# A change to a kernel

A Trainium2 kernel in raw Bass for eight cores. Each change is traced through the code before it is run; then its result is given, and at the end why.

## The inputs

From the reference program:

~~~python
kernel_name = 'mk_recurrent_d1_jaxref_1024_1e9bef'
~~~

The reference program's inputs, by name, type and shape, before any split over the cores:

~~~text
L0_attn_x: float32 [16, 2048, 1024]
L0_attn_Wq: float32 [1024, 1024]
L0_attn_Wk: float32 [1024, 1024]
L0_attn_Wv: float32 [1024, 2048]
L0_attn_Wg: float32 [1024, 2048]
L0_attn_Wo: float32 [2048, 1024]
L0_attn_gn_weight: float32 [512]
L0_ffn_w_gate: int32 [3072, 1024]
L0_ffn_w_up: int32 [3072, 1024]
L0_ffn_w_down: int32 [1024, 3072]
~~~

## The kernel

This version passes the check below. Parts that the changes do not touch are left out, as marked.

~~~python
import numpy as np
import ml_dtypes
import concourse.bass as bass
import concourse.mybir as mybir
from concourse.bass_utils import run_bass_kernel_spmd
BF = ml_dtypes.bfloat16
F32 = mybir.dt.float32
BF16 = mybir.dt.bfloat16
I32 = mybir.dt.int32
AF = mybir.ActivationFunctionType
ALU = mybir.AluOpType
NCORE = 8
SEQ = 2
T = 2048
D = 1024
H = 4
DV = 512
KC = D // 128
HID = 3072
HM = HID // 128
NB = 4
NCH = 16
EPS = 1e-5
Q127 = 1.0 / 127.0
SQRT2 = 1.4142135623730951
MAGIC = float(0x5F3759DF)
GAMMAS = [1.0 - 2.0 ** (-5.0 - h) for h in range(H)]
GC = [g ** 128 for g in GAMMAS]
class Sem:
    def __init__(self, nc, name):
        self.h = nc.alloc_semaphore(name)
        self.n = 0
class Lane:
    def __init__(self):
        self.q = []
        self.seen = {}
    def wait(self, *toks):
        for tok in toks:
            if tok is None:
                continue
            sem, v = tok
            if v <= 0 or self.seen.get(sem, 0) >= v:
                continue
            self.seen[sem] = v
            self.q.append((None, sem, v))
    def do(self, fn, sem=None, k=1):
        self.q.append((fn, sem, k))
        if sem is None:
            return None
        sem.n += k
        return (sem, sem.n)
    def replay(self, eng):
        for fn, sem, k in self.q:
            if fn is None:
                eng.wait_ge(sem.h, k)
            else:
                ins = fn(eng)
                if sem is not None:
                    ins.then_inc(sem.h, k)
def _host_consts():
    f = np.arange(128, dtype=np.float64)
    inv_freq = 1.0 / (10000.0 ** (2.0 * f / 256.0))
    ang = np.outer(inv_freq, np.arange(T, dtype=np.float64))
    cosb = np.cos(ang).astype(BF)
    sinb = np.sin(ang).astype(BF)
    j = np.arange(128)
    idm = np.zeros((128, 256), dtype=np.float64)
    idm[:, 0:128] = np.eye(128)
    idm[:, 128:256] = (j[None, :] >= j[:, None])
    sml = np.zeros((128, 8), dtype=np.float64)
    for h in range(H):
        sml[:, h] = GAMMAS[h] ** (127.0 - j)
        c = GAMMAS[h] ** (j + 1.0) / 16.0
        sml[:, 4 + h] = 1024.0 * EPS / (c * c)
    return cosb, sinb, idm.astype(BF), sml.astype(np.float32)
def build_nc():
    nc = bass.Bass("TRN2", target_bir_lowering=False)
    DT = nc.dram_tensor
    x_d = DT("x", [SEQ * T, D], F32, kind="ExternalInput")
    wq_d = DT("wq", [H, 128, 2048], F32, kind="ExternalInput")
    wk_d = DT("wk", [H, 128, 2048], F32, kind="ExternalInput")
    wv_d = DT("wv", [H, 128, 4096], F32, kind="ExternalInput")
    wg_d = DT("wgt", [H, 128, 4096], F32, kind="ExternalInput")
    wo_d = DT("wo", [128, 16 * D], F32, kind="ExternalInput")
    gn_d = DT("gn", [128, 4], F32, kind="ExternalInput")
    fgw_d = DT("fgw", [HM, 128, D], I32, kind="ExternalInput")
    fuw_d = DT("fuw", [HM, 128, D], I32, kind="ExternalInput")
    fdw_d = DT("fdw", [128, HM * D], I32, kind="ExternalInput")
    cos_d = DT("cosb", [128, T], BF16, kind="ExternalInput")
    sin_d = DT("sinb", [128, T], BF16, kind="ExternalInput")
    idm_d = DT("idm", [128, 256], BF16, kind="ExternalInput")
    sml_d = DT("sml", [128, 8], F32, kind="ExternalInput")
    wgu_bf = DT("wgu_bf", [HM, 128, 2048], BF16, kind="Internal")
    og_sp = DT("og_sp", [SEQ * NCH, 128, 2048], BF16, kind="Internal")
    out_d = DT("out", [SEQ * T, D], F32, kind="ExternalOutput")
    base = (nc.sbuf_base + 31) // 32 * 32
    room = (nc.sbuf_usable_end - base) // 32 * 32
    nc.alloc_sbuf_tensor("arena", [128, room // 2], BF16)
    pos = [base]
    def at(name, cols, dt, offset):
        return nc.alloc_sbuf_tensor_at(name, [128, cols], dt, offset=offset)
    def take(nbytes):
        o = pos[0]
        pos[0] += (nbytes + 31) // 32 * 32
        assert pos[0] <= base + room, (pos[0], base + room)
        return o
    def new(name, cols, dt):
        return at(name, cols, dt, take(cols * (4 if dt == F32 else 2)))
    cos_sb = new("cos_sb", T, BF16)
    sin_sb = new("sin_sb", T, BF16)
    idm_sb = new("idm_sb", 256, BF16)
    sml_sb = new("sml_sb", 8, F32)
    gn_sb = new("gn_sb", 4, F32)
    ss_sb = new("ss_sb", 4, F32)
    st_sb = new("st_sb", 2 * 12, F32)
    mv_sb = new("mv_sb", 2 * 2, F32)
    nl_sb = new("nl_sb", 2 * 4, F32)
    nr_sb = new("nr_sb", 4 * 4, F32)
    xnT = new("xnT", KC * T, BF16)
    o_wo = take(32768)
    wo_sb = at("wo_sb", 16 * D, BF16, o_wo)
    xa = at("xa", 8 * D, F32, o_wo)
    r1 = take(24576)
    wgu = at("wgu", 6 * 2048, BF16, r1)
    r2 = take(49152)
    wd_sb = at("wd_sb", HM * D, BF16, r2)
    WB = []
# ... lines 128 to 133 left out
    BL = []
# ... lines 135 to 139 left out
    ogl = at("ogl", 2 * 2048, BF16, z1)
# ... lines 141 to 148 left out
    ox = [at("ox0", D, F32, z3), at("ox1", D, F32, z2), at("ox2", D, F32, z2 + 4096)]
    z4 = take(4096)
    g2 = at("g2", D, F32, z4)
    atm = at("atm", 2 * 128, BF16, z4)
    dump = at("dump", 512, BF16, z4 + 512)
    st0 = at("st0", 4 * 12, F32, z4 + 1536)
    mv0 = at("mv0", 4 * 2, F32, z4 + 1536 + 256)
    nl0 = at("nl0", 20, F32, z4 + 1536 + 320)
    sg = new("sg", 3 * 512, BF16)
    xl = new("xl", 2 * D, F32)
    xn = new("xn", 2 * D, BF16)
    ring = [nc.alloc_psum_tensor(f"R{i}", [128, 512], F32) for i in range(4)]
    OA = nc.alloc_psum_tensor("OA", [128, 1024], F32)
    U = nc.alloc_psum_tensor("U", [128, 1024], F32)
    S = {n: Sem(nc, n) for n in (
        "pe act dve poolc const gn wo0 "
        "xl0 xl1 xa0 xa1 xa2 xa3 xa4 xa5 xa6 xa7 ox0 ox1 ox2 st0 st1 st2 "
        "ogs0 ogs1 ogs2 ogs3 kt0 kt1 xt0 xt1 xt2 xt3 ogl0 ogl1 cs0 cs1 cs2 cs3 "
        "wgu0 wgu1 wgu2 wgu3 wgu4 wgu5 wdb wdc pc0 pc1 pc2 pc3 "
        "wqA wkA wvA wgA wqB wkB wvB wgB wqC wkC wvC wgC").split()}
    PE, ACT, DVE, POOL, SP = Lane(), Lane(), Lane(), Lane(), Lane()
    sPE, sACT, sDVE, sPC = S["pe"], S["act"], S["dve"], S["poolc"]
    def dma(lane, sem, out, in_):
        return lane.do(lambda e: e.dma_start(out=out, in_=in_), sem, 16)
    def dma_t(sem, out, in_):
        return SP.do(lambda e: e.dma_start_transpose(out=out, in_=in_), sem, 16)
    ring_free = [None] * 4
    ring_i = [0]
    free = {"U": None, ("O", 0): None, ("O", 1): None}
    g2_free = [None]
    w_tok = {}
    w_use = [None] * 3
    xn_tok = {}
    xl_tok, xl_free = [None] * 2, [None] * 2
    xn_free = [None] * 2
    blk_free = [dict(q=None, k=None, v=None, g=None) for _ in range(2)]
    rope_tok, v_tok, g_tok = {}, {}, {}
    rope_last = [None]
    ox_tok, ox_free = [None] * 3, [None] * 3
    kt_tok, kt_free = {}, [None] * 2
    eraw_free = [None] * 2
    t_const = [None]
    gn_tok = [None]
    def consts():
        for o_, i_ in ((idm_sb, idm_d), (sml_sb, sml_d)):
            t_const[0] = dma(SP, S["const"], o_[:, :], i_[:, :])
    def gn_load():
        gn_tok[0] = dma(SP, S["gn"], gn_sb[:, :], gn_d[:, :])
    cs_tok = [None] * NB
    def cs_load(n):
        for o_, i_ in ((cos_sb, cos_d), (sin_sb, sin_d)):
            cs_tok[n] = dma(SP, S[f"cs{n}"], o_[:, n * 512:(n + 1) * 512], i_[:, n * 512:(n + 1) * 512])
    def rsqrt16(lane, sem, tok, v, y, a, z):
        lane.wait(tok)
        t = lane.do(lambda e: e.tensor_scalar(out=y.bitcast(I32), in0=v.bitcast(I32), scalar1=-0.5,
                                              scalar2=MAGIC, op0=ALU.mult, op1=ALU.add), sem)
        for p, q, c in ((y, z, -3.0), (z, y, -12.0)):
            lane.wait(t)
            t = lane.do(lambda e, p=p: e.tensor_scalar(out=a, in0=p, scalar1=p, scalar2=v,
                                                       op0=ALU.mult, op1=ALU.mult), sem)
            lane.wait(t)
            t = lane.do(lambda e, p=p, q=q, c=c: e.tensor_scalar(out=q, in0=a, scalar1=c, scalar2=p,
                                                                 op0=ALU.add, op1=ALU.mult), sem)
        return t
    def ln_load(s, t):
        b = t % 2
        SP.wait(xl_free[b])
        row = s * T + t * 128
        xl_tok[b] = dma(SP, S[f"xl{b}"], xl[:, b * D:(b + 1) * D], x_d[row:row + 128, :])
    def ln_norm(s, t):
# ... lines 219 to 232 left out
        t3 = DVE.do(lambda e: e.tensor_scalar(out=xn[:, b * D:(b + 1) * D], in0=xs,
                                              scalar1=mv_sb[:, b * 2:b * 2 + 1],
                                              scalar2=nl_sb[:, b * 4 + 1:b * 4 + 2],
                                              op0=ALU.subtract, op1=ALU.mult), sDVE)
        xl_free[b] = t3
        return t3
    xa_tok, xa_free = [None] * 8, [None] * 8
    xn0_free = [None] * 8
    def xa_load(t):
        q = t % 8
        SP.wait(xa_free[q])
        xa_tok[q] = dma(SP, S[f"xa{q}"], xa[:, q * D:(q + 1) * D], x_d[t * 128:(t + 1) * 128, :])
    st_last = [None] * 4
    def ln0_stats(t):
        c = t % 4
        xs = xa[:, (t % 8) * D:(t % 8 + 1) * D]
        DVE.wait(xa_tok[t % 8], st_last[c])
        DVE.do(lambda e: e.bn_stats(out=st0[:, c * 12:c * 12 + 6], in_=xs[:, 0:512]))
        t0 = DVE.do(lambda e: e.bn_stats(out=st0[:, c * 12 + 6:c * 12 + 12], in_=xs[:, 512:1024]), sDVE)
        DVE.wait(t0)
        st_last[c] = DVE.do(lambda e: e.bn_aggr(out=mv0[:, c * 2:c * 2 + 2],
                                                in_=st0[:, c * 12:c * 12 + 12]), sDVE)
    def ln0_chain(c0, m):
        v, y, z, a, nb = (nl0[:, o + c0:o + c0 + m] for o in (0, 4, 8, 12, 16))
        mv = mv0[:, 2 * c0:2 * (c0 + m)].rearrange("p (t w) -> p w t", w=2)
        DVE.wait(st_last[c0 + m - 1])
        t = DVE.do(lambda e: e.tensor_scalar(out=v, in0=mv[:, 1, :], scalar1=256.0, scalar2=256.0 * EPS,
                                             op0=ALU.mult, op1=ALU.add), sDVE)
        DVE.wait(t)
        t = DVE.do(lambda e: e.tensor_scalar(out=y.bitcast(I32), in0=v.bitcast(I32), scalar1=-0.5,
                                             scalar2=MAGIC, op0=ALU.mult, op1=ALU.add), sDVE)
        for p, q, k in ((y, z, -3.0), (z, y, -12.0)):
            DVE.wait(t)
            t = DVE.do(lambda e, p=p: e.tensor_mul(out=a, in0=p, in1=p), sDVE)
            DVE.wait(t)
            t = DVE.do(lambda e: e.tensor_mul(out=a, in0=a, in1=v), sDVE)
            DVE.wait(t)
            t = DVE.do(lambda e, p=p, q=q, k=k: e.scalar_tensor_tensor(out=q, in0=a, scalar=k, in1=p,
                                                                       op0=ALU.add, op1=ALU.mult), sDVE)
        DVE.wait(t)
        return DVE.do(lambda e: e.scalar_tensor_tensor(out=nb, in0=mv[:, 0, :], scalar=-1.0, in1=y,
                                                       op0=ALU.mult, op1=ALU.mult), sDVE)
    def ln0_apply(t, t_chain, act):
        c, b = t % 4, t % 8
        xs = xa[:, b * D:(b + 1) * D]
        dst = xn0[:, b * D:(b + 1) * D]
        if not act:
            DVE.wait(t_chain, xn0_free[b])
            tok = DVE.do(lambda e: e.tensor_scalar(out=dst, in0=xs, scalar1=mv0[:, c * 2:c * 2 + 1],
                                                   scalar2=nl0[:, 4 + c:5 + c],
                                                   op0=ALU.subtract, op1=ALU.mult), sDVE)
        else:
            ACT.wait(t_chain, xn0_free[b])
            tok = ACT.do(lambda e: e.activation(out=dst, in_=xs, func=AF.Identity, scale=nl0[:, 4 + c:5 + c],
                                                bias=nl0[:, 16 + c:17 + c]), sACT)
        xa_free[b] = tok
        st_last[c] = tok
        return tok
    def xnT_tile(t):
        return xnT[:, :].rearrange("p (k t) -> p k t", k=KC)[:, :, t * 128:(t + 1) * 128]
    def ln_trans_pe(t, t_norm):
        r = ring_i[0] % 4
        ring_i[0] += 1
        X = ring[r][:, :].bitcast(BF16)
        PE.wait(t_const[0], t_norm, ring_free[r])
        def tr(e):
            for k in range(KC):
                ins = e.transpose(X[:, k * 128:(k + 1) * 128],
                                  xn0[:, t * D + k * 128:t * D + (k + 1) * 128], idm_sb[:, 0:128])
            return ins
        t_pe = PE.do(tr, sPE)
        xn0_free[t % 8] = t_pe
        ACT.wait(t_pe)
        ring_free[r] = ACT.do(lambda e: e.copy(out=xnT_tile(t), in_=X.rearrange("p (k t) -> p k t", k=KC)), sACT)
        xn_tok[(0, t)] = ring_free[r]
    def ln0_trans(t, t_norm):
        b = t % 8
        SP.wait(t_norm)
        xn_tok[(0, t)] = xn0_free[b] = dma_t(S[f"xt{t % 4}"], xnT_tile(t), xn0[:, b * D:(b + 1) * D])
    def ln_trans(s, t, t_norm, t_room):
        b = t % 2
        SP.wait(t_norm, t_room)
        xn_tok[(s, t)] = xn_free[b] = dma_t(S[f"xt{t % 4}"], xnT_tile(t), xn[:, b * D:(b + 1) * D])
    def group(mm, *toks):
        r = ring_i[0] % 4
        ring_i[0] += 1
        PE.wait(ring_free[r], *toks)
        def go(e):
            for k in range(KC):
                l, m = mm(k)
                ins = e.matmul(ring[r][:, :], l, m, start=(k == 0), stop=(k == KC - 1))
            return ins
        return r, PE.do(go, sPE)
    def g_qk(s, bi, which, d):
        h, n = bi // 4, bi % 4
        wi = (0, 1, 2, 1)[h]
        w = WB[wi][which]
        r, tok = group(lambda k: (w[:, k * 256 + d * 128:k * 256 + (d + 1) * 128],
                                  xnT[:, k * T + n * 512:k * T + (n + 1) * 512]),
                       w_tok[(s, h, which)], *(xn_tok[(s, 4 * n + u)] for u in range(4)))
        e0 = which * 1024 + d * 512
        ACT.wait(tok, eraw_free[which])
        t_ev = ACT.do(lambda e: e.copy(out=eraw[:, e0:e0 + 512], in_=ring[r][:, :]), sACT)
        ring_free[r] = t_ev
        if d == 1:
            rope(s, bi, which, t_ev)
    def rope(s, bi, which, t_ev):
        n, sl = bi % 4, bi % 2
        er = eraw[:, which * 1024:(which + 1) * 1024].rearrange("p (d t) -> p d t", d=2)
        c_ = cos_sb[:, n * 512:(n + 1) * 512].unsqueeze(1).to_broadcast([128, 2, 512])
        s_ = sin_sb[:, n * 512:(n + 1) * 512].unsqueeze(1).to_broadcast([128, 2, 512])
        A3 = ropeA[:, :].rearrange("p (d t) -> p d t", d=2)
        B3 = ropeB[:, :].rearrange("p (d t) -> p d t", d=2)
        dst = BL[sl][which]
        DVE.wait(cs_tok[n], t_ev, rope_last[0])
        DVE.do(lambda e: e.tensor_mul(out=A3, in0=er, in1=c_))
        t1 = DVE.do(lambda e: e.tensor_mul(out=B3, in0=er, in1=s_), sDVE)
        eraw_free[which] = t1
        DVE.wait(t1, blk_free[sl]["q" if which == 0 else "k"])
        DVE.do(lambda e: e.tensor_sub(out=dst[:, 0:512], in0=ropeA[:, 0:512], in1=ropeB[:, 512:1024]))
        rope_tok[(s, bi, which)] = DVE.do(
            lambda e: e.tensor_add(out=dst[:, 512:1024], in0=ropeA[:, 512:1024], in1=ropeB[:, 0:512]), sDVE)
        rope_last[0] = rope_tok[(s, bi, which)]
        if which == 1:
            SP.wait(rope_last[0], kt_free[sl], ox_free[0])
            kt_tok[(s, bi)] = dma_t(S[f"kt{sl}"], ktok[:, sl * 1024:(sl + 1) * 1024].rearrange("p (c t) -> p c t", c=8),
                                    dst[:, :])
    def g_vg(s, bi, which, cc):
        h, n, sl = bi // 4, bi % 4, bi % 2
        wi = (0, 1, 2, 1)[h]
        w = WB[wi][which]
        t0 = n * 512 + cc * 128
        r, tok = group(lambda k: (xnT[:, k * T + t0:k * T + t0 + 128], w[:, k * 512:(k + 1) * 512]),
                       w_tok[(s, h, which)], xn_tok[(s, 4 * n + cc)])
        dst = BL[sl][which][:, cc * 512:(cc + 1) * 512]
        if which == 2:
            ACT.wait(t_const[0], tok, blk_free[sl]["v"])
            t_ev = ACT.do(lambda e: e.activation(out=dst, in_=ring[r][:, :], func=AF.Identity,
                                                 scale=sml_sb[:, h:h + 1]), sACT)
            v_tok[(s, bi, cc)] = t_ev
        else:
            ACT.wait(tok, blk_free[sl]["g"])
            t_ev = ACT.do(lambda e: e.activation(out=dst, in_=ring[r][:, :], func=AF.Silu), sACT)
            g_tok[(s, bi, cc)] = t_ev
        ring_free[r] = t_ev
        if which == 3 and cc == 3:
            w_use[wi] = tok
    def proj(s, bi, g):
        if g < 4:
            g_qk(s, bi, g // 2, g % 2)
        else:
            g_vg(s, bi, 2 if g < 8 else 3, g % 4)
    class Ret:
        def __init__(self, s):
            self.s = s
            self.m, self.u, self.o, self.st, self.sq, self.og, self.r = ({} for _ in range(7))
            self.store = [None] * 4
            self.og_room = ox_free[2]
        def where(self, i):
            h, c = i // 16, i % 16
            bi = h * 4 + c // 4
            return h, c, bi, c % 4, bi % 2
        def scores(self, i):
# ... lines 396 to 398 left out
            ring_i[0] += 1
            PE.wait(rope_tok[(self.s, bi, 0)], rope_tok[(self.s, bi, 1)], ring_free[r])
            def sc(e):
                for d in range(2):
                    o = d * 512 + cc * 128
                    ins = e.matmul(ring[r][:, 0:128], kT[:, o:o + 128], qT[:, o:o + 128],
                                   start=(d == 0), stop=(d == 1))
                return ins
            t_at = PE.do(sc, sPE)
            DVE.wait(t_const[0], t_at, self.o.get(i - 2), g2_free[0])
            a = (i % 2) * 128
            self.m[i] = DVE.do(lambda e: e.scalar_tensor_tensor(
# ... lines 411 to 413 left out
        def upd(self, i):
# ... lines 415 to 418 left out
            b = sl * 1024 + cc * 128
            PE.wait(kt_tok[(self.s, bi)], v_tok[(self.s, bi, cc)], free["U"])
            def um(e):
                for d in range(2):
                    ins = e.matmul(U[:, d * 512:(d + 1) * 512], ktok[:, b + d * 512:b + d * 512 + 128],
                                   vt[:, cc * 512:(cc + 1) * 512], start=True, stop=True)
                return ins
            self.u[i] = PE.do(um, sPE)
            if cc == 3 or c == 14:
                kt_free[sl] = self.u[i]
            DVE.wait(self.u[i], self.o.get(i - 1))
            dst, src = Sb[(c + 1) % 2], Sb[c % 2]
            if c == 0:
                self.st[i + 1] = DVE.do(lambda e: e.tensor_copy(out=dst[:, :], in_=U[:, :]), sDVE)
            else:
                DVE.wait(self.st[i])
                self.st[i + 1] = DVE.do(lambda e: e.scalar_tensor_tensor(
                    out=dst[:, :], in0=src[:, :], scalar=float(GC[h]), in1=U[:, :],
                    op0=ALU.mult, op1=ALU.add), sDVE)
            free["U"] = self.st[i + 1]
        def out(self, i):
# ... lines 440 to 442 left out
            ob = (i % 2) * 512
            PE.wait(self.m[i], v_tok[(self.s, bi, cc)], free["O", i % 2])
            if c > 0:
                PE.wait(self.st[i])
            def om(e):
                ins = e.matmul(OA[:, ob:ob + 512], atm[:, a:a + 128], vt[:, cc * 512:(cc + 1) * 512],
                               start=True, stop=(c == 0))
                if c > 0:
                    for d in range(2):
                        o = d * 512 + cc * 128
                        ins = e.matmul(OA[:, ob:ob + 512], qT[:, o:o + 128],
                                       Sb[c % 2][:, d * 512:(d + 1) * 512], start=False, stop=(d == 1))
                return ins
            self.o[i] = PE.do(om, sPE)
            ACT.wait(self.o[i], self.og.get(i - 4), self.sq.get(i - 1), g2_free[0])
            self.sq[i] = ACT.do(lambda e: e.activation(
                out=dump[:, :], in_=OA[:, ob:ob + 512], func=AF.Square, scale=SQRT2,
                accum_out=ss_sb[:, i % 4:i % 4 + 1]), sACT)
            q = i % 4
            POOL.wait(t_const[0], self.sq[i], self.og.get(i - 4))
            v_ = nr_sb[:, 4 * q:4 * q + 1]
            t = POOL.do(lambda e: e.tensor_scalar(
# ... lines 465 to 473 left out
        def gate(self, i):
            h, c, bi, cc, sl = self.where(i)
            gg = BL[sl][3]
            q = i % 4
            DVE.wait(self.r[i], g_tok[(self.s, bi, cc)], self.store[i % 4], self.og_room)
            b, ob = (i % 4) * 512, (i % 2) * 512
            self.og[i] = DVE.do(lambda e: e.scalar_tensor_tensor(
# ... lines 481 to 483 left out
            if cc == 3:
                blk_free[sl]["g"] = self.og[i]
            SP.wait(self.og[i])
            self.store[i % 4] = dma(SP, S[f"ogs{i % 4}"], og_sp[self.s * NCH + c, :, h * 512:(h + 1) * 512],
                                    og[:, b:b + 512])
        def slot(self, j):
            i, part = j // 3, j % 3
            if part == 0:
                if 0 <= i < 64:
                    self.upd(i)
            elif part == 1:
                if 0 <= i + 1 < 64:
                    self.scores(i + 1)
                if 0 <= i - 1 < 64:
                    self.gate(i - 1)
            else:
                if 0 <= i < 64:
                    self.out(i)
    w_src = ((wq_d, "wq"), (wk_d, "wk"), (wv_d, "wv"), (wg_d, "wg"))
    def w_load(s, h, which, j):
        wi = (0, 1, 2, 1)[h]
        src, p = w_src[which]
        POOL.wait(w_use[wi])
        if (s, h) == (0, 2):
            POOL.wait(*xn0_free)
        w_tok[(s, h, which)] = dma(POOL, S[p + "ABC"[wi]], WB[wi][which][:, j * 1024:(j + 1) * 1024],
                                   src[h, :, j * 1024:(j + 1) * 1024])
    def w_pieces(s, h):
        return [(s, h, w, j) for w in ((2, 0, 1, 3) if (s, h) == (0, 0) else (0, 1, 2, 3)) for j in range(4 if w > 1 else 2)]
    pc_tok = [None] * 4
    def precast(m, up):
        q = m // 6
        pc_tok[q] = dma(POOL, S[f"pc{q}"], wgu_bf[m, :, up * 1024:(up + 1) * 1024], (fgw_d, fuw_d)[up][m, :, :])
    wo_tok = [None]
    def wo_load(k):
        POOL.wait(*xa_free)
        wo_tok[0] = dma(POOL, S["wo0"], wo_sb[:, k * D:(k + 1) * D], wo_d[:, k * D:(k + 1) * D])
    def wo_scale():
        POOL.wait(wo_tok[0], gn_tok[0])
        for k in range(16):
            wo_tok[0] = POOL.do(lambda e, k=k: e.tensor_scalar(
                out=wo_sb[:, k * D:(k + 1) * D], in0=wo_sb[:, k * D:(k + 1) * D],
                scalar1=gn_sb[:, k % 4:k % 4 + 1], scalar2=2.0, op0=ALU.mult, op1=ALU.mult), sPC)
    def wd_load(m):
        up = m // 12
        POOL.wait(w_use[1 + up])
        wd_tok[up] = dma(POOL, S["wdc" if up else "wdb"], wd_sb[:, m * D:(m + 1) * D], fdw_d[:, m * D:(m + 1) * D])
    paced = {}
    def pace(s, first, last, fns):
        for n, f in enumerate(fns):
            paced.setdefault((s, first + n * (last - first + 1) // len(fns)), []).append(f)
    for s_ in range(SEQ):
        for h_, first, last in ((1, 2, 11), (2, 18, 27), (3, 30, 37)):
            pace(s_, first, last, [lambda a=a: w_load(*a) for a in w_pieces(s_, h_)])
        pace(s_, 46, 61, [lambda m=m: wd_load(m) for m in range(12, 24)])
    pieces = [lambda m=m, up=up: precast(m, up) for m in range(HM) for up in range(2)]
# ... lines 540 to 552 left out
    def wgu_load(m):
        q = n_wgu[0] % 6
        n_wgu[0] += 1
        SP.wait(wgu_free[q], pc_tok[m // 6])
        wgu_tok[q] = dma(SP, S[f"wgu{q}"], wgu[:, q * 2048:(q + 1) * 2048], wgu_bf[m, :, :])
    def gate_up(s, b, m, up):
        q = m % 6
        w0 = q * 2048 + up * 1024
        r, tok = group(lambda k: (wgu[:, w0 + k * 128:w0 + (k + 1) * 128],
                                  xnT[:, k * T + b * 512:k * T + (b + 1) * 512]),
                       wgu_tok[q])
        g0 = (m % 3) * 512
        if not up:
            ACT.wait(tok, sg_free[m % 3])
            t_ev = ACT.do(lambda e: e.activation(out=sg[:, g0:g0 + 512], in_=ring[r][:, :],
                                                 func=AF.Silu, scale=Q127), sACT)
            ring_free[r] = t_ev
            h_tok["g", m] = t_ev
        else:
            wgu_free[q] = tok
            DVE.wait(tok, h_tok["g", m], f_last[0])
            if b == 0:
                DVE.wait(*(blk_free[m // 12][w] for w in "qkvg"))
# ... lines 576 to 581 left out
    ogl_tok, ogl_free = [None] * 2, [None] * 2
    def ogl_load(s, t, ret):
        q = t % 2
        SP.wait(ogl_free[q], *ret.store)
        ogl_tok[q] = dma_t(S[f"ogl{q}"], ogl[:, q * 2048:(q + 1) * 2048].rearrange("p (c t) -> p c t", c=16),
                           og_sp[s * NCH + t, :, :])
    def ox_load(s, t):
        q = t % 3
        row = s * T + t * 128
        SP.wait(ox_free[q])
        ox_tok[q] = dma(SP, S[f"ox{q}"], ox[q][:, :], x_d[row:row + 128, :])
    def tile_out(s, b, tt):
        t = b * 4 + tt
        PE.wait(free["U"], wd_tok[0], wd_tok[1])
        n_last = [None]
        def fm(e, k):
            for n in range(2):
                ins = e.matmul(U[:, n * 512:(n + 1) * 512],
                               hT[:, k * 512 + tt * 128:k * 512 + (tt + 1) * 128],
                               wd_sb[:, k * D + n * 512:k * D + (n + 1) * 512],
                               start=(k == 0), stop=(k == HM - 1))
            return ins
        for k in range(HM):
            PE.wait(h_tok[k])
            n_last[0] = PE.do(lambda e, k=k: fm(e, k), sPE if k == HM - 1 else None)
        t_f = n_last[0]
        f_last[0] = t_f
        ACT.wait(t_f, g2_free[0])
        t_g = ACT.do(lambda e: e.activation(out=g2[:, :], in_=U[:, :], func=AF.Silu,
                                            scale=Q127 * Q127), sACT)
        free["U"] = t_g
        PE.wait(ogl_tok[t % 2], wo_tok[0], free["O", 0], free["O", 1])
        def sm(e):
            for k in range(16):
                for n in range(2):
                    ins = e.matmul(OA[:, n * 512:(n + 1) * 512],
                                   ogl[:, (t % 2) * 2048 + k * 128:(t % 2) * 2048 + (k + 1) * 128],
                                   wo_sb[:, k * D + n * 512:k * D + (n + 1) * 512],
                                   start=(k == 0), stop=(k == 15))
            return ins
        t_s = PE.do(sm, sPE)
        ogl_free[t % 2] = t_s
        DVE.wait(t_s, t_g)
        t_m = DVE.do(lambda e: e.tensor_mul(out=g2[:, :], in0=g2[:, :], in1=OA[:, :]), sDVE)
        free["O", 0] = free["O", 1] = t_m
        DVE.wait(t_m, ox_tok[t % 3])
        t_a = DVE.do(lambda e: e.tensor_add(out=ox[t % 3][:, :], in0=ox[t % 3][:, :], in1=g2[:, :]), sDVE)
        g2_free[0] = t_a
        SP.wait(t_a)
        row = s * T + t * 128
        ox_free[t % 3] = dma(SP, S[f"st{t % 3}"], out_d[row:row + 128, :], ox[t % 3][:, :])
        return t_f, t_s
    def warm(n):
        PE.wait(t_const[0])
        for _ in range(n):
            PE.do(lambda e: e.matmul(ring[3][:, 0:256], idm_sb[:, 0:128], idm_sb[:, :], start=True, stop=True))
    def order(s):
        qk, v, g = (0, 1, 2, 3), (4, 5, 6, 7), (8, 9, 10, 11)
        if s:
            return [(bi, x) for bi in range(16) for x in qk + v + g]
        first = [(0, v), (0, qk), (1, v), (0, g), (1, qk), (1, g)]
        for bi in (2, 3):
            first += [(bi, v[:2]), (bi, qk), (bi, v[2:]), (bi, g)]
        first += [(bi, qk + v + g) for bi in range(4, 16)]
        return [(bi, x) for bi, xs in first for x in xs]
    ln_tok = {}
    def ln0_pair(t):
        ln0_stats(t)
        ln0_stats(t + 1)
        ln_tok["c"] = ln0_chain(t % 4, 2)
    def apply0(t, act):
        ln_tok[t] = ln0_apply(t, ln_tok["c"], act)
    for t in (0, 1):
        xa_load(t)
    consts()
    for t in (2, 3, 4, 5):
        xa_load(t)
    cs_load(0)
    for t in (6, 7):
        xa_load(t)
    cs_load(1)
    for n, a_ in enumerate(w_pieces(0, 0)):
        if n in (2, 4, 8):
            POOL.wait(xa_tok[{2: 0, 4: 3, 8: 5}[n]])
        w_load(*a_)
    ACT.wait(t_const[0])
    ACT.do(lambda e: e.activation(out=dump[:, 0:128], in_=idm_sb[:, 0:128], func=AF.Silu))
    warm(32)
    ln0_pair(0)
    apply0(0, False)
    apply0(1, True)
    ln_trans_pe(0, ln_tok[0])
    ln_trans_pe(1, ln_tok[1])
    warm(24)
    ln0_pair(2)
    apply0(2, False)
    apply0(3, True)
    ln0_pair(4)
    for t in range(8, 12):
        xa_load(t)
    cs_load(2)
    cs_load(3)
    gn_load()
    def ln0_step(p):
        if p < 2:
            ln_trans_pe(p + 2, ln_tok[p + 2])
        elif p == 3:
            apply0(4, True)
            apply0(5, True)
        elif p == 5:
            ln0_pair(6)
            apply0(6, False)
        elif p == 7:
            apply0(7, True)
            ln_trans_pe(4, ln_tok[4])
            ln_trans_pe(5, ln_tok[5])
        elif p == 9:
            ln_trans_pe(6, ln_tok[6])
            ln_trans_pe(7, ln_tok[7])
            for t in range(12, 16):
                xa_load(t)
        elif 12 <= p < 40:
            t, n = 8 + 4 * (p // 12 - 1), p % 12
            if p < 24 and n < 4 or p >= 24 and n in (0, 1, 4, 6):
                ln0_stats(t + (n if p < 24 else (0, 1, 4, 6).index(n)))
            elif n == (4 if p < 24 else 7):
                ln_tok["c"] = ln0_chain(0, 4)
            elif n in (8, 10):
                for u in (t + n - 8, t + n - 7):
                    apply0(u, True)
                    ln0_trans(u, ln_tok[u])
    for s in range(SEQ):
        ret = Ret(s)
        for p, (bi, g) in enumerate(order(s)):
            ret.slot(p - 12)
            proj(s, bi, g)
            if s == 0:
                ln0_step(p)
            bi = p // 12
            if p % 12 < 11:
                continue
# ... lines 723 to 728 left out
        for b in range(NB):
            for m in range(HM):
# ... lines 731 to 736 left out
                if b == 0 and 1 <= m < 13:
                    POOL.wait(h_tok["g", m])
                    wd_load(m - 1)
                if s == 0 and b == 0 and m == 13:
                    wo_scale()
                if m == 18:
                    if b == 0:
                        ogl_free[0] = ogl_free[1] = ret.o[63]
                        SP.wait(rope_tok[(s, 15, 0)], rope_tok[(s, 15, 1)], *ret.store)
                    ogl_load(s, 4 * b, ret)
                    ogl_load(s, 4 * b + 1, ret)
# ... lines 748 to 770 left out
        if s + 1 < SEQ:
# ... lines 772 to 774 left out
            w_use[1] = w_use[2] = f_last[0]
            DVE.wait(ox_free[1])
    SP.wait(*ox_free)
    with nc.Block() as blk:
        @blk.sync
        def _(e):
            SP.replay(e)
        @blk.tensor
        def _(e):
            PE.replay(e)
        @blk.scalar
        def _(e):
            ACT.replay(e)
        @blk.vector
        def _(e):
            DVE.replay(e)
        @blk.gpsimd
        def _(e):
            POOL.replay(e)
    return nc
_NC_CACHE = None
def kernel(L0_attn_x, L0_attn_Wq, L0_attn_Wk, L0_attn_Wv, L0_attn_Wg,
# ... lines 797 to 801 left out
    C = np.ascontiguousarray
    x = f32(L0_attn_x)
    def heads(w, n):
        return C(f32(w).reshape(KC, 128, H, n).transpose(2, 1, 0, 3).reshape(H, 128, KC * n))
    wq, wk = heads(L0_attn_Wq, 256), heads(L0_attn_Wk, 256)
    wv, wg = heads(L0_attn_Wv, 512), heads(L0_attn_Wg, 512)
    wo = C(f32(L0_attn_Wo).reshape(16, 128, D).transpose(1, 0, 2).reshape(128, 16 * D))
    gn = C(f32(L0_attn_gn_weight).reshape(4, 128).T)
    def ffn(w):
        return C(i32(w).reshape(HM, 128, KC, 128).transpose(0, 3, 2, 1).reshape(HM, 128, D))
    fgw, fuw = ffn(L0_ffn_w_gate), ffn(L0_ffn_w_up)
    fdw = C(i32(L0_ffn_w_down).T.reshape(HM, 128, D).transpose(1, 0, 2).reshape(128, HM * D))
    cosb, sinb, idm, sml = _host_consts()
    if _NC_CACHE is None:
        _NC_CACHE = build_nc()
    nc = _NC_CACHE
    in_maps = []
    for c in range(NCORE):
        in_maps.append({
            "x": C(x[c * SEQ:(c + 1) * SEQ].reshape(SEQ * T, D)),
            "wq": wq, "wk": wk, "wv": wv, "wgt": wg, "wo": wo, "gn": gn,
            "fgw": fgw, "fuw": fuw, "fdw": fdw,
            "cosb": cosb, "sinb": sinb, "idm": idm, "sml": sml,
        })
    res = run_bass_kernel_spmd(nc, in_maps, core_ids=list(range(NCORE)))
    outs = [r["out"].reshape(SEQ, T, D) for r in res.results]
    return np.concatenate(outs, axis=0)
~~~

## The check

Each version is built for the chip and then run in the instruction-level simulator with its race detector on. The run must end, and the outputs must be finite and agree with the reference within bounds. A version can fail by a data race, a semaphore race, a deadlock, NaN or inf, wrong values, a read of memory that it has not written, or a refusal by the build. The simulator fills memory that was never written with NaN and refuses most reads of bytes that still belong to an earlier tile.

## Change 1, to the kernel above

~~~diff
--- before.py
+++ after.py
@@ -88,8 +88,7 @@
     fdw_d = DT("fdw", [128, HM * D], I32, kind="ExternalInput")
     cos_d = DT("cosb", [128, T], BF16, kind="ExternalInput")
     sin_d = DT("sinb", [128, T], BF16, kind="ExternalInput")
-    idm_d = DT("idm", [128, 256], BF16, kind="ExternalInput")
-    sml_d = DT("sml", [128, 8], F32, kind="ExternalInput")
+    cst_d = DT("cst", [128, 136], F32, kind="ExternalInput")
     wgu_bf = DT("wgu_bf", [HM, 128, 2048], BF16, kind="Internal")
     og_sp = DT("og_sp", [SEQ * NCH, 128, 2048], BF16, kind="Internal")
     out_d = DT("out", [SEQ * T, D], F32, kind="ExternalOutput")
@@ -108,8 +107,9 @@
         return at(name, cols, dt, take(cols * (4 if dt == F32 else 2)))
     cos_sb = new("cos_sb", T, BF16)
     sin_sb = new("sin_sb", T, BF16)
-    idm_sb = new("idm_sb", 256, BF16)
-    sml_sb = new("sml_sb", 8, F32)
+    cst_sb = new("cst_sb", 136, F32)
+    idm_sb = cst_sb[:, 0:128].bitcast(BF16)
+    sml_sb = cst_sb[:, 128:136]
     gn_sb = new("gn_sb", 4, F32)
     ss_sb = new("ss_sb", 4, F32)
     st_sb = new("st_sb", 2 * 12, F32)
@@ -161,7 +161,7 @@
     OA = nc.alloc_psum_tensor("OA", [128, 1024], F32)
     U = nc.alloc_psum_tensor("U", [128, 1024], F32)
     S = {n: Sem(nc, n) for n in (
-        "pe act dve poolc const gn wo0 "
+        "pe act dve poolc const gn wo0 w0 w1 w2 w3 w4 w5 w6 w7 w8 w9 w10 w11 "
         "xl0 xl1 xa0 xa1 xa2 xa3 xa4 xa5 xa6 xa7 ox0 ox1 ox2 st0 st1 st2 "
         "ogs0 ogs1 ogs2 ogs3 kt0 kt1 xt0 xt1 xt2 xt3 ogl0 ogl1 cs0 cs1 cs2 cs3 "
         "wgu0 wgu1 wgu2 wgu3 wgu4 wgu5 wdb wdc pc0 pc1 pc2 pc3 "
@@ -190,14 +190,14 @@
     t_const = [None]
     gn_tok = [None]
     def consts():
-        for o_, i_ in ((idm_sb, idm_d), (sml_sb, sml_d)):
-            t_const[0] = dma(SP, S["const"], o_[:, :], i_[:, :])
+        t_const[0] = dma(SP, S["const"], cst_sb[:, :], cst_d[:, :])
     def gn_load():
         gn_tok[0] = dma(SP, S["gn"], gn_sb[:, :], gn_d[:, :])
     cs_tok = [None] * NB
     def cs_load(n):
         for o_, i_ in ((cos_sb, cos_d), (sin_sb, sin_d)):
             cs_tok[n] = dma(SP, S[f"cs{n}"], o_[:, n * 512:(n + 1) * 512], i_[:, n * 512:(n + 1) * 512])
+        return cs_tok[n]
     def rsqrt16(lane, sem, tok, v, y, a, z):
         lane.wait(tok)
         t = lane.do(lambda e: e.tensor_scalar(out=y.bitcast(I32), in0=v.bitcast(I32), scalar1=-0.5,
@@ -242,6 +242,7 @@
         q = t % 8
         SP.wait(xa_free[q])
         xa_tok[q] = dma(SP, S[f"xa{q}"], xa[:, q * D:(q + 1) * D], x_d[t * 128:(t + 1) * 128, :])
+        return xa_tok[q]
     st_last = [None] * 4
     def ln0_stats(t):
         c = t % 4
@@ -252,26 +253,18 @@
         DVE.wait(t0)
         st_last[c] = DVE.do(lambda e: e.bn_aggr(out=mv0[:, c * 2:c * 2 + 2],
                                                 in_=st0[:, c * 12:c * 12 + 12]), sDVE)
-    def ln0_chain(c0, m):
-        v, y, z, a, nb = (nl0[:, o + c0:o + c0 + m] for o in (0, 4, 8, 12, 16))
-        mv = mv0[:, 2 * c0:2 * (c0 + m)].rearrange("p (t w) -> p w t", w=2)
-        DVE.wait(st_last[c0 + m - 1])
-        t = DVE.do(lambda e: e.tensor_scalar(out=v, in0=mv[:, 1, :], scalar1=256.0, scalar2=256.0 * EPS,
-                                             op0=ALU.mult, op1=ALU.add), sDVE)
-        DVE.wait(t)
-        t = DVE.do(lambda e: e.tensor_scalar(out=y.bitcast(I32), in0=v.bitcast(I32), scalar1=-0.5,
-                                             scalar2=MAGIC, op0=ALU.mult, op1=ALU.add), sDVE)
-        for p, q, k in ((y, z, -3.0), (z, y, -12.0)):
-            DVE.wait(t)
-            t = DVE.do(lambda e, p=p: e.tensor_mul(out=a, in0=p, in1=p), sDVE)
-            DVE.wait(t)
-            t = DVE.do(lambda e: e.tensor_mul(out=a, in0=a, in1=v), sDVE)
-            DVE.wait(t)
-            t = DVE.do(lambda e, p=p, q=q, k=k: e.scalar_tensor_tensor(out=q, in0=a, scalar=k, in1=p,
-                                                                       op0=ALU.add, op1=ALU.mult), sDVE)
-        DVE.wait(t)
-        return DVE.do(lambda e: e.scalar_tensor_tensor(out=nb, in0=mv[:, 0, :], scalar=-1.0, in1=y,
-                                                       op0=ALU.mult, op1=ALU.mult), sDVE)
+    def ln0_chain(t, act):
+        c = t % 4
+        v, y, z, a, nb = (nl0[:, o + c:o + c + 1] for o in (0, 4, 8, 12, 16))
+        DVE.wait(st_last[c])
+        tok = DVE.do(lambda e: e.tensor_scalar(out=v, in0=mv0[:, 2 * c + 1:2 * c + 2], scalar1=256.0,
+                                               scalar2=256.0 * EPS, op0=ALU.mult, op1=ALU.add), sDVE)
+        tok = rsqrt16(DVE, sDVE, tok, v, y, a, z)
+        if act:
+            DVE.wait(tok)
+            tok = DVE.do(lambda e: e.scalar_tensor_tensor(out=nb, in0=mv0[:, 2 * c:2 * c + 1],
+                                                          scalar=-1.0, in1=y, op0=ALU.mult, op1=ALU.mult), sDVE)
+        return tok
     def ln0_apply(t, t_chain, act):
         c, b = t % 4, t % 8
         xs = xa[:, b * D:(b + 1) * D]
@@ -313,23 +306,27 @@
         b = t % 2
         SP.wait(t_norm, t_room)
         xn_tok[(s, t)] = xn_free[b] = dma_t(S[f"xt{t % 4}"], xnT_tile(t), xn[:, b * D:(b + 1) * D])
-    def group(mm, *toks):
+    def group(mm, *toks, parts=((0, None),)):
         r = ring_i[0] % 4
         ring_i[0] += 1
         PE.wait(ring_free[r], *toks)
-        def go(e):
-            for k in range(KC):
+        def go(e, k0, k1):
+            for k in range(k0, k1):
                 l, m = mm(k)
                 ins = e.matmul(ring[r][:, :], l, m, start=(k == 0), stop=(k == KC - 1))
             return ins
-        return r, PE.do(go, sPE)
+        for n, (k0, t_w) in enumerate(parts):
+            k1 = parts[n + 1][0] if n + 1 < len(parts) else KC
+            PE.wait(t_w)
+            tok = PE.do(lambda e, k0=k0, k1=k1: go(e, k0, k1), sPE if k1 == KC else None)
+        return r, tok
     def g_qk(s, bi, which, d):
         h, n = bi // 4, bi % 4
         wi = (0, 1, 2, 1)[h]
         w = WB[wi][which]
         r, tok = group(lambda k: (w[:, k * 256 + d * 128:k * 256 + (d + 1) * 128],
                                   xnT[:, k * T + n * 512:k * T + (n + 1) * 512]),
-                       w_tok[(s, h, which)], *(xn_tok[(s, 4 * n + u)] for u in range(4)))
+                       *(xn_tok[(s, 4 * n + u)] for u in range(4)), parts=w_tok[(s, h, which)])
         e0 = which * 1024 + d * 512
         ACT.wait(tok, eraw_free[which])
         t_ev = ACT.do(lambda e: e.copy(out=eraw[:, e0:e0 + 512], in_=ring[r][:, :]), sACT)
@@ -363,7 +360,7 @@
         w = WB[wi][which]
         t0 = n * 512 + cc * 128
         r, tok = group(lambda k: (xnT[:, k * T + t0:k * T + t0 + 128], w[:, k * 512:(k + 1) * 512]),
-                       w_tok[(s, h, which)], xn_tok[(s, 4 * n + cc)])
+                       xn_tok[(s, 4 * n + cc)], parts=w_tok[(s, h, which)])
         dst = BL[sl][which][:, cc * 512:(cc + 1) * 512]
         if which == 2:
             ACT.wait(t_const[0], tok, blk_free[sl]["v"])
@@ -506,10 +503,16 @@
         POOL.wait(w_use[wi])
         if (s, h) == (0, 2):
             POOL.wait(*xn0_free)
-        w_tok[(s, h, which)] = dma(POOL, S[p + "ABC"[wi]], WB[wi][which][:, j * 1024:(j + 1) * 1024],
-                                   src[h, :, j * 1024:(j + 1) * 1024])
+        own = (s, h) == (0, 0)
+        sem = S[f"w{(0, 2, 4, 8)[which] + j}" if own else p + "ABC"[wi]]
+        tok = dma(POOL, sem, WB[wi][which][:, j * 1024:(j + 1) * 1024], src[h, :, j * 1024:(j + 1) * 1024])
+        if own:
+            w_tok.setdefault((s, h, which), []).append((j * (2 if which > 1 else 4), tok))
+        else:
+            w_tok[(s, h, which)] = [(0, tok)]
+        return tok
     def w_pieces(s, h):
-        return [(s, h, w, j) for w in ((2, 0, 1, 3) if (s, h) == (0, 0) else (0, 1, 2, 3)) for j in range(4 if w > 1 else 2)]
+        return [(s, h, w, j) for w in range(4) for j in range(4 if w > 1 else 2)]
     pc_tok = [None] * 4
     def precast(m, up):
         q = m // 6
@@ -611,109 +614,113 @@
                                             scale=Q127 * Q127), sACT)
         free["U"] = t_g
         PE.wait(ogl_tok[t % 2], wo_tok[0], free["O", 0], free["O", 1])
-        def sm(e):
-            for k in range(16):
-                for n in range(2):
-                    ins = e.matmul(OA[:, n * 512:(n + 1) * 512],
-                                   ogl[:, (t % 2) * 2048 + k * 128:(t % 2) * 2048 + (k + 1) * 128],
-                                   wo_sb[:, k * D + n * 512:k * D + (n + 1) * 512],
-                                   start=(k == 0), stop=(k == 15))
-            return ins
-        t_s = PE.do(sm, sPE)
-        ogl_free[t % 2] = t_s
-        DVE.wait(t_s, t_g)
-        t_m = DVE.do(lambda e: e.tensor_mul(out=g2[:, :], in0=g2[:, :], in1=OA[:, :]), sDVE)
-        free["O", 0] = free["O", 1] = t_m
-        DVE.wait(t_m, ox_tok[t % 3])
-        t_a = DVE.do(lambda e: e.tensor_add(out=ox[t % 3][:, :], in0=ox[t % 3][:, :], in1=g2[:, :]), sDVE)
-        g2_free[0] = t_a
-        SP.wait(t_a)
-        row = s * T + t * 128
-        ox_free[t % 3] = dma(SP, S[f"st{t % 3}"], out_d[row:row + 128, :], ox[t % 3][:, :])
+        pieces = [(0, 1024, OA[:, :])]
+        if s == SEQ - 1 and t == NCH - 1:
+            PE.wait(*ring_free)
+            pieces = [(0, 512, OA[:, 0:512]), (512, 256, OA[:, 512:768]), (768, 256, ring[0][:, 0:256])]
+        for c0, w, bank in pieces:
+            c1 = c0 + w
+            def sm(e, c0=c0, w=w, bank=bank):
+                for k in range(16):
+                    for c in range(0, w, 512):
+                        n = min(512, w - c)
+                        ins = e.matmul(bank[:, c:c + n],
+                                       ogl[:, (t % 2) * 2048 + k * 128:(t % 2) * 2048 + (k + 1) * 128],
+                                       wo_sb[:, k * D + c0 + c:k * D + c0 + c + n], start=(k == 0), stop=(k == 15))
+                return ins
+            t_s = PE.do(sm, sPE)
+            ogl_free[t % 2] = t_s
+            DVE.wait(t_s, t_g)
+            t_m = DVE.do(lambda e, c0=c0, c1=c1, bank=bank: e.tensor_mul(out=g2[:, c0:c1], in0=g2[:, c0:c1],
+                                                                         in1=bank), sDVE)
+            free["O", 0] = free["O", 1] = t_m
+            DVE.wait(t_m, ox_tok[t % 3])
+            t_a = DVE.do(lambda e, c0=c0, c1=c1: e.tensor_add(out=ox[t % 3][:, c0:c1], in0=ox[t % 3][:, c0:c1],
+                                                              in1=g2[:, c0:c1]), sDVE)
+            g2_free[0] = t_a
+            SP.wait(t_a)
+            row = s * T + t * 128
+            ox_free[t % 3] = dma(SP, S[f"st{t % 3}"], out_d[row:row + 128, c0:c1], ox[t % 3][:, c0:c1])
         return t_f, t_s
+    t_dump = DVE.do(lambda e: e.memset(dump[:, :], 0.0), sDVE)
     def warm(n):
-        PE.wait(t_const[0])
+        PE.wait(t_dump)
         for _ in range(n):
-            PE.do(lambda e: e.matmul(ring[3][:, 0:256], idm_sb[:, 0:128], idm_sb[:, :], start=True, stop=True))
+            PE.do(lambda e: e.matmul(ring[3][:, 0:256], dump[:, 0:128], dump[:, 0:256], start=True, stop=True))
     def order(s):
         qk, v, g = (0, 1, 2, 3), (4, 5, 6, 7), (8, 9, 10, 11)
         if s:
             return [(bi, x) for bi in range(16) for x in qk + v + g]
-        first = [(0, v), (0, qk), (1, v), (0, g), (1, qk), (1, g)]
+        first = [(0, v), (0, qk[:2]), (1, v), (0, qk[2:]), (0, g), (1, qk), (1, g)]
         for bi in (2, 3):
             first += [(bi, v[:2]), (bi, qk), (bi, v[2:]), (bi, g)]
         first += [(bi, qk + v + g) for bi in range(4, 16)]
         return [(bi, x) for bi, xs in first for x in xs]
     ln_tok = {}
-    def ln0_pair(t):
+    def ln0(t, act):
         ln0_stats(t)
-        ln0_stats(t + 1)
-        ln_tok["c"] = ln0_chain(t % 4, 2)
-    def apply0(t, act):
-        ln_tok[t] = ln0_apply(t, ln_tok["c"], act)
-    for t in (0, 1):
-        xa_load(t)
+        ln_tok[t] = ln0_apply(t, ln0_chain(t, act), act)
+    stream = []
+    def in_turn(lane, fn):
+        if len(stream) > 3:
+            lane.wait(stream[-3])
+        stream.append(fn())
+    def x_turn(*ts):
+        for t in ts:
+            in_turn(SP, lambda: xa_load(t))
+    def w_turn(which, *js):
+        for j in js:
+            in_turn(POOL, lambda: w_load(0, 0, which, j))
+    def cs_turn(*ns):
+        for n in ns:
+            in_turn(SP, lambda: cs_load(n))
+    x_turn(0, 1)
     consts()
-    for t in (2, 3, 4, 5):
-        xa_load(t)
-    cs_load(0)
-    for t in (6, 7):
-        xa_load(t)
-    cs_load(1)
-    for n, a_ in enumerate(w_pieces(0, 0)):
-        if n in (2, 4, 8):
-            POOL.wait(xa_tok[{2: 0, 4: 3, 8: 5}[n]])
-        w_load(*a_)
-    ACT.wait(t_const[0])
-    ACT.do(lambda e: e.activation(out=dump[:, 0:128], in_=idm_sb[:, 0:128], func=AF.Silu))
-    warm(32)
-    ln0_pair(0)
-    apply0(0, False)
-    apply0(1, True)
+    x_turn(2, 3)
+    w_turn(2, 0, 1, 2, 3)
+    w_turn(0, 0, 1)
+    x_turn(4, 5)
+    cs_turn(0)
+    x_turn(6, 7)
+    w_turn(1, 0, 1)
+    w_turn(3, 0, 1, 2, 3)
+    cs_turn(1)
+    ACT.wait(t_dump)
+    ACT.do(lambda e: e.activation(out=sg[:, 0:128], in_=dump[:, 0:128], func=AF.Silu))
+    warm(50)
+    ln0(0, True)
     ln_trans_pe(0, ln_tok[0])
+    warm(10)
+    ln0(1, True)
     ln_trans_pe(1, ln_tok[1])
-    warm(24)
-    ln0_pair(2)
-    apply0(2, False)
-    apply0(3, True)
-    ln0_pair(4)
-    for t in range(8, 12):
-        xa_load(t)
-    cs_load(2)
-    cs_load(3)
-    gn_load()
+    ln0(2, True)
+    ln0(3, True)
+    x_turn(8, 9, 10, 11)
     def ln0_step(p):
         if p < 2:
             ln_trans_pe(p + 2, ln_tok[p + 2])
         elif p == 3:
-            apply0(4, True)
-            apply0(5, True)
-        elif p == 5:
-            ln0_pair(6)
-            apply0(6, False)
-        elif p == 7:
-            apply0(7, True)
-            ln_trans_pe(4, ln_tok[4])
-            ln_trans_pe(5, ln_tok[5])
-        elif p == 9:
-            ln_trans_pe(6, ln_tok[6])
-            ln_trans_pe(7, ln_tok[7])
-            for t in range(12, 16):
-                xa_load(t)
-        elif 12 <= p < 40:
-            t, n = 8 + 4 * (p // 12 - 1), p % 12
-            if p < 24 and n < 4 or p >= 24 and n in (0, 1, 4, 6):
-                ln0_stats(t + (n if p < 24 else (0, 1, 4, 6).index(n)))
-            elif n == (4 if p < 24 else 7):
-                ln_tok["c"] = ln0_chain(0, 4)
-            elif n in (8, 10):
-                for u in (t + n - 8, t + n - 7):
-                    apply0(u, True)
-                    ln0_trans(u, ln_tok[u])
+            ln0(4, True)
+            ln0(5, False)
+        elif p == 4:
+            ln0(6, True)
+            ln0(7, False)
+        if 4 <= p < 8:
+            ln_trans_pe(p, ln_tok[p])
+        elif p == 11:
+            cs_turn(2, 3)
+            x_turn(12, 13, 14, 15)
+            gn_load()
+        elif 12 <= p < 36 and p % 12 in (1, 3, 5, 7):
+            t = 8 + 4 * (p // 12 - 1) + (p % 12) // 2
+            ln0(t, True)
+            ln0_trans(t, ln_tok[t])
+    late = {15: (-2,), 16: (0,), 17: (1,), 18: (2, 3), 19: (4, 5), 20: (6, 7), 21: (8,), 22: (9, 10), 23: (11,)}
     for s in range(SEQ):
         ret = Ret(s)
         for p, (bi, g) in enumerate(order(s)):
-            ret.slot(p - 12)
+            for j in late.get(p, ()) if s == 0 and p < 24 else (p - 12,):
+                ret.slot(j)
             proj(s, bi, g)
             if s == 0:
                 ln0_step(p)
@@ -812,6 +819,7 @@
     fgw, fuw = ffn(L0_ffn_w_gate), ffn(L0_ffn_w_up)
     fdw = C(i32(L0_ffn_w_down).T.reshape(HM, 128, D).transpose(1, 0, 2).reshape(128, HM * D))
     cosb, sinb, idm, sml = _host_consts()
+    cst = np.concatenate([idm.view(np.float32), sml], axis=1)
     if _NC_CACHE is None:
         _NC_CACHE = build_nc()
     nc = _NC_CACHE
@@ -821,7 +829,7 @@
             "x": C(x[c * SEQ:(c + 1) * SEQ].reshape(SEQ * T, D)),
             "wq": wq, "wk": wk, "wv": wv, "wgt": wg, "wo": wo, "gn": gn,
             "fgw": fgw, "fuw": fuw, "fdw": fdw,
-            "cosb": cosb, "sinb": sinb, "idm": idm, "sml": sml,
+            "cosb": cosb, "sinb": sinb, "cst": cst,
         })
     res = run_bass_kernel_spmd(nc, in_maps, core_ids=list(range(NCORE)))
     outs = [r["out"].reshape(SEQ, T, D) for r in res.results]
~~~

### Trace

1. The hunks in order:
- `idm_d` and `sml_d` become `cst_d` [128,136] F32. In SBUF, `cst_sb` carries views `idm_sb` and `sml_sb`.
- Twelve semaphores `w0`..`w11` are added.
- `consts` becomes one DMA; `cs_load` and `xa_load` return tokens.
- `ln0_chain` handles one tile, through `rsqrt16`.
- `group` takes `parts`, and `g_qk`/`g_vg` pass `w_tok` lists. `w_load` uses one semaphore per piece for (0,0).
- `tile_out` works in pieces; for the last tile it also uses `ring[0]`.
- `warm` reads a memset `dump`; `order(0)` changes; `in_turn` paces loads on SP and POOL.
- `ln0_step` and the `late` slot table change, as do the host `cst` and its map entry.

2. Constants. The host `idm.view(np.float32)` turns [128,256] BF16 into [128,128] F32, and `sml` adds 8 columns, giving 136. `cst_sb` takes 544 bytes, where the old pair took 512 + 32 = 544, so no later offset moves. `idm_sb` is columns 0:128 bitcast to BF16, hence 256 columns, and `sml_sb` is 128:136. `ring[r][:, :].bitcast(BF16)` already changes width the same way, though over a full row. Here the row step would have to become 272, which rests on the bitcast. Every identity or scale read printed waits `t_const[0]`, now (const,16) from the only DMA. Unseen reads in `scores` and `out` are preceded by printed `DVE.wait(t_const[0], ...)` and `POOL.wait(t_const[0], ...)`.

3. Semaphores. The old list holds 63 names and the new one 75, against 256 in the Trainium skill's overview. Index `(0, 2, 4, 8)[which] + j` gives wq 0-1, wk 2-3, wv 4-7, wg 8-11, all distinct. Each is raised once, to 16. For (1,0) the unused `wqA` group starts from n=0, and the last token covers all pieces.

4. Weight parts. `wq` piece 0 holds 1024 columns, 4 values of k at 256 each, so starts are 0 and 4. `wv` piece j holds 2 values of k at 512 each, so starts are 0,2,4,6. In `group`, part (0,tok0) runs k=0..1, and the last part runs 6..7 with k1=8=KC and takes `sPE`. Earlier parts have sem None, and `tok` is overwritten by the final one. Start stays at k=0 and stop at k=7. Lists are appended in j order by `w_turn`. Later heads use `[(0, tok)]`, a single full part. Does a matmul read a piece not yet landed? No: `PE.wait(t_w)` precedes each part.

5. Paced stream. It runs x0,x1,x2,x3,wv0-3,wq0-1,x4,x5,cs0,x6,x7,wk0-1,wg0-3,cs1,x8-11,cs2,cs3,x12-15. wv0 waits x1 (xa1>=16), wv3 waits wv0, x4 waits wv3, wk0 waits cs0, x8 waits wg2, x11 waits x8 (xa0>=32), x15 waits x12. Could the second use of an xa semaphore meet a wait for 16? POOL's xa waits end with wg0 on x7. x8 follows wg2 and also waits `xa_free[0]`, itself behind xa0>=16, so the 16 has been consumed. Every wait names a token already emitted, so no cycle arises across lanes.

6. Memset and warmup. `t_dump` is the first DVE instruction (dve=1). `dump` spans z4+512..z4+1536 and `st0` begins at z4+1536, so they are disjoint; `dump[:, 0:256]` is inside 512 columns. PE and ACT wait `t_dump`. The first later write of `dump` is ACT's Square in `out(0)`, which waits `self.o[0]`, a later PE instruction; matmuls complete in program order. The Silu writes `sg`, next written by ACT in `gate_up` far behind PE-dependent waits. Warm matmuls target `ring[3]`. Its next writer is the transpose of tile 2 (rings 0 and 1 go to tiles 0 and 1, ring 2 to projection p=0), on PE too.

7. Layer norm chain. With c=t%4, v,y,z,a,nb are columns c, 4+c, 8+c, 12+c, 16+c. `rsqrt16` computes p*p*v, then (a-3)*p, then (a-12)*z. The first step gives -2y', the second 16y'', and v is 256(var+eps), so y is 1/sqrt(var+eps), as before. Each dependent op waits. `nb` is missing for act=False, and the DVE apply uses only mv0 and y. Reuse at t=4 waits `st_last[0]`, the apply of tile 0, before mv0 or nl0 change.

8. Order and availability. p0-3 are v of block 0, p4-5 q, p6-9 v of block 1, p10-11 k, p12-15 g, p16-19 qk, p20-23 g. Tile 2 is transposed at step 0 and read at p=2. Norms 4,5 come at step 3 and 6,7 at step 4, with transposes 4..7 at steps 4..7. p=6 needs tile 4, and p=9 needs tile 7 from step 7. Tiles 8..11 come at 13,15,17,19 and are used from p=24; tiles 12..15 at 25,27,29,31, used from 36. `xa_load(12)` at step 11 waits `xa_free[4]`, set at step 3. cs2 is emitted at 11, before the block 2 rope.

9. Shared xt semaphore: can tile 12's DMA help meet the wait for tile 8? p=24 groups v cc=0 behind xt0>=16, and ACT evicts that group before it applies tile 12 at step 25. SP waits that apply. Tile 9 is consumed at p=25 before 13, and tiles 10 and 11 by q at p=26 before 14 and 15. Each first count is complete when the second DMA issues.

10. `late`. Slot j=-2 gives scores(0) at p=15, after k rope at p=11. Then 0 at 16, 1 at 17, 2,3 at 18, 4,5 at 19, 6,7 at 20, 8 at 21, 9,10 at 22, 11 at 23, and 12 at p=24. Only -1 is skipped, and its part 2 has i=-1, which does nothing. scores(4) at p=22 needs block 1 ropes from p<=19; gate(0) at p=19 needs g from p=12. Block 2 reuses slot 0: v at p=24 follows out(3) at p=23, q,k at p=26 follow scores(3) and upd(3), and g at p=32 follows gate(3) at p=25. The lines recording the q,k,v frees are left out, but those calls precede the reuse.

11. Aliases. The (0,2) weight load waits all `xn0_free`, and `wo_load` waits `xa_free`. The new applies are emitted no later than the old last ones (p=31 against p=34), so those waits do not lose a tile through this change. The pacing loop itself is left out.

12. Last output tile. Pieces are OA 0:512, OA 512:768 and ring[0] 0:256; columns 0..511, 512..767, 768..1023 cover the row. Can DVE read a bank that PE writes? Piece 1 occupies OA's first bank, piece 2 the second, piece 3 a ring bank, all different. `PE.wait(*ring_free)` guards ring[0]. DVE waits each `t_s`, and each multiply takes at most one PSUM input. Three stores share st0, but only the final value is waited in `SP.wait(*ox_free)`, and they read disjoint columns. Ordinary tiles keep one 1024-wide piece with the same two 512-column matmuls. Callbacks bind c0, c1 and bank as defaults, so replay sees the right piece.

13. Forecast. No fault follows from the printed lines. The riskiest new access is tile 12's transpose on xt0 beside tile 8's count, closed by `SP.wait(t_norm)` behind ACT's eviction of p=24. A smaller doubt is the widening bitcast of a partial row. The version should pass.

Verdict before the run: it passes the check (chance of passing: 87 in 100).

### Result

The version passed the check.

## Why change 1 passed

A near version produced NaN or inf:

~~~text
NonfiniteError: cst has 4 nan elements, 0.011488970588235293%
~~~

From that version to this one:

~~~diff
--- before.py
+++ after.py
@@ -89,5 +89,5 @@
     cos_d = DT("cosb", [128, T], BF16, kind="ExternalInput")
     sin_d = DT("sinb", [128, T], BF16, kind="ExternalInput")
-    cst_d = DT("cst", [128, 272], BF16, kind="ExternalInput")
+    cst_d = DT("cst", [128, 136], F32, kind="ExternalInput")
     wgu_bf = DT("wgu_bf", [HM, 128, 2048], BF16, kind="Internal")
     og_sp = DT("og_sp", [SEQ * NCH, 128, 2048], BF16, kind="Internal")
@@ -108,8 +108,7 @@
     cos_sb = new("cos_sb", T, BF16)
     sin_sb = new("sin_sb", T, BF16)
-    o_cst = take(544)
-    cst_sb = at("cst_sb", 272, BF16, o_cst)
-    idm_sb = at("idm_sb", 256, BF16, o_cst)
-    sml_sb = at("sml_sb", 8, F32, o_cst + 512)
+    cst_sb = new("cst_sb", 136, F32)
+    idm_sb = cst_sb[:, 0:128].bitcast(BF16)
+    sml_sb = cst_sb[:, 128:136]
     gn_sb = new("gn_sb", 4, F32)
     ss_sb = new("ss_sb", 4, F32)
@@ -257,11 +256,12 @@
     def ln0_chain(t, act):
         c = t % 4
-        y = nl0[:, 4 + c:5 + c]
+        v, y, z, a, nb = (nl0[:, o + c:o + c + 1] for o in (0, 4, 8, 12, 16))
         DVE.wait(st_last[c])
-        tok = DVE.do(lambda e: e.tensor_scalar(out=y, in0=mv0[:, 2 * c + 1:2 * c + 2], scalar1=EPS, scalar2=-0.5,
-                                               op0=ALU.add, op1=ALU.mult), sDVE)
+        tok = DVE.do(lambda e: e.tensor_scalar(out=v, in0=mv0[:, 2 * c + 1:2 * c + 2], scalar1=256.0,
+                                               scalar2=256.0 * EPS, op0=ALU.mult, op1=ALU.add), sDVE)
+        tok = rsqrt16(DVE, sDVE, tok, v, y, a, z)
         if act:
             DVE.wait(tok)
-            tok = DVE.do(lambda e: e.scalar_tensor_tensor(out=nl0[:, 16 + c:17 + c], in0=mv0[:, 2 * c:2 * c + 1],
+            tok = DVE.do(lambda e: e.scalar_tensor_tensor(out=nb, in0=mv0[:, 2 * c:2 * c + 1],
                                                           scalar=-1.0, in1=y, op0=ALU.mult, op1=ALU.mult), sDVE)
         return tok
@@ -686,5 +686,4 @@
     w_turn(3, 0, 1, 2, 3)
     cs_turn(1)
-    x_turn(8, 9, 10, 11)
     ACT.wait(t_dump)
     ACT.do(lambda e: e.activation(out=sg[:, 0:128], in_=dump[:, 0:128], func=AF.Silu))
@@ -697,4 +696,5 @@
     ln0(2, True)
     ln0(3, True)
+    x_turn(8, 9, 10, 11)
     def ln0_step(p):
         if p < 2:
@@ -820,5 +820,5 @@
     fdw = C(i32(L0_ffn_w_down).T.reshape(HM, 128, D).transpose(1, 0, 2).reshape(128, HM * D))
     cosb, sinb, idm, sml = _host_consts()
-    cst = np.concatenate([idm.view(np.uint16), sml.view(np.uint16)], axis=1).view(BF)
+    cst = np.concatenate([idm.view(np.float32), sml], axis=1)
     if _NC_CACHE is None:
         _NC_CACHE = build_nc()
~~~

The most fragile point is packing two dtypes into one input. The near version declares `cst` as [128, 272] BF16 and joins `sml.view(np.uint16)` to the identity. Its tensor has 128 × 272 = 34816 elements, and 4 / 34816 is 0.011489 %, the figure in the message. The high half of a finite float32 is a finite bf16. The low half is mantissa bits, which can form a NaN pattern, so the four most likely sit in low halves of `sml`. The bytes are sound constants; the message rejects them under the declared dtype.

This version keeps that right with `np.concatenate([idm.view(np.float32), sml], axis=1)` and `cst_d` [128, 136] F32. `idm` holds only 0 and 1, so a pair read as float32 is 0, 0x00003F80, 0x3F800000 or 0x3F803F80, all finite. `idm_sb` and `sml_sb` then view the same 544 bytes.

The near version also lacked `rsqrt16`, leaving y = -0.5 × (var + EPS). It also issued `x_turn(8, 9, 10, 11)` before `ln0(0, True)` set `xa_free[0]`. The message names neither, and neither outcome was run. Here the chain calls `rsqrt16`, and the loads follow `ln0(3, True)`.

On a chip. No chip run of this version is shown, and a pass in the simulator leaves that open.

The trace in hindsight. The forecast was right. Steps 5 and 7 close the two silent differences, the xa reuse and the inverse root. Step 2 fixes layout and waits but never tests whether the reinterpreted values are finite, the one fault the near version's message shows. Step 10 is false at "Only -1 is skipped": the old loop ran slots -12 to 11 for p below 24, while `late` holds -2 and 0 to 11, so -12 to -3 are skipped too, eleven in all. Each does nothing, since every index they reach is below 0. The result settles, in this checker, the doubt on the widening bitcast of a partial row. Steps 2, 10 and 11 rest partly on left-out lines: reads of the constants, records of block frees, pacing.

To carry over. When constants of two dtypes are packed into one input, check that every element is finite in the dtype of each view through which an instruction or a DMA reads it, since this checker tests it so: 0/1 bf16 pairs survive a float32 view, while float32 low halves may be NaN as bf16.
